# A change to a kernel

A Trainium2 kernel in raw Bass. Each change is traced through the code before it is run; then its result is given, and at the end why.

## The inputs

From the reference program:

~~~python
kernel_name = 'mk_conv_preact_d2_conv_nchw256_38b39b'
~~~

The reference program's inputs, by name, type and shape:

~~~text
x: float32 [8, 256, 64, 64]
L0_conv_w_qkv: float32 [768, 256]
L0_conv_w_kg: float32 [36, 192]
L0_conv_b_kg: float32 [36]
L0_conv_alpha: float32 []
L0_conv_beta: float32 []
L0_conv_w_proj: float32 [256, 256]
L1_conv_w_off: float32 [27, 256, 3, 3]
L1_conv_b_off: float32 [27]
L1_conv_w: float32 [256, 256, 3, 3]
~~~

## The kernel

This version passes the check below. Parts that the changes do not touch are left out, as marked.

~~~python
from contextlib import ExitStack
import concourse.bass as bass
from concourse import mybir
F32 = mybir.dt.float32
U32 = mybir.dt.uint32
I32 = mybir.dt.int32
BF16 = mybir.dt.bfloat16
ALU = mybir.AluOpType
ACT = mybir.ActivationFunctionType
AX = mybir.AxisListType
P = 128
C = 256
H = W = 64
L = H * W
CH = 512
NCH = L // CH
RO = 8
EW = W + 2
EH = H + 1
NE = EW * EH
NX = 8
NG = 10
NV = 6
NBANK = 6
NE_BUF = 8
NVT = 13
UNITS = NCH * 9
PAIRS = 2 * UNITS
LEAD = 30
LEAST = 4
BURST = 3
FIRST = 4
PROJ = 2
ADD = 2
LAST = 8
HOP = 3
NFIRST, NCONST = 9, 8
NST, ST = 6, 4
WEIGHT = {"st1": 5, "n.aggr": 2, "n.mean": 1, "n.dev": 4, "n.var": 1, "n.root": 1, "n.fin": 2,
          "qkv": 6, "s": 5, "ext": 6, "lt": 3, "soft.max": 5, "soft.mix": 9, "soft.turn": 3, "sel": 5, "pv": 8,
          "proj": 7, "proj.end": 8, "tp": 7, "om": 7, "ot": 4, "w.pos": 5, "w.mix": 11}
class Rotation:
    def __init__(self, n):
        self.idle = [(k, None) for k in range(n)]
        self.place, self.before, self.turn, self.fills = {}, {}, {}, {}
        self.count, self.filled = [0] * n, [0] * n
    def take(self, use):
        k, before = self.idle.pop(0)
        self.count[k] += 1
        self.filled[k] += use[0] != "lg"
        self.place[use], self.before[use] = k, before
        self.turn[use], self.fills[use] = self.count[k], self.filled[k]
    def give(self, use):
        self.idle.append((self.place[use], use))
def alternate(*streams):
    streams = list(streams)
    while streams:
        for g in list(streams):
            step = next(g, "end")
            if step == "end":
                streams.remove(g)
            else:
                yield step
def order_of_steps(NB):
    IDLE = ("idle",)
    have_kv, have_x1 = set(), set()
    offsets_run = [False]
    def hop(n):
        for _ in range(n):
            yield IDLE
    def norm(j, b):
        if j == 1:
            yield ("n.aggr", j, b)
            yield from hop(HOP)
        for kind in ("n.mean", "n.dev", "n.var", "n.root", "n.fin"):
            yield (kind, j, b)
            yield from hop(HOP)
    def stats1(b):
        for c in range(NCH):
            yield ("st1", b, c)
            if b > 0 and NCH * b + c + NST < NCH * NB:
                yield ("st1.load", *divmod(NCH * b + c + NST, NCH))
        yield ("st1.aggr", b)
    def qkv(b, c):
        yield ("xn", b, c)
        for n in range(8):
            yield ("qkv", b, c, n)
        have_kv.add((b, c))
        yield ("qkv.end", b, c)
    def scores(b, c):
        for bank in range(2):
            while bank == 1 and c + 1 < NCH and (b, c + 1) not in have_kv:
                yield IDLE
            for hp in range(2):
                yield ("s", b, c, bank, hp)
            yield IDLE
            yield ("ext", b, c, bank)
        yield ("lg.out", b, c)
        yield ("lt", b, c)
    def mix(b, c):
        alone = HOP if c == NCH - 1 else 0
        for kind in ("soft.max", "soft.exp", "soft.mix", "soft.turn", "soft.out"):
            yield (kind, b, c)
            yield from hop(alone)
        while c > 0 and (b, c - 1) not in have_x1:
            yield IDLE
        for hp in range(2):
            for bank in range(2):
                yield ("sel", b, c, bank, hp)
            yield from hop(1 + alone)
            yield ("pv", b, c, hp)
    def project(b, c):
        for _ in range(PROJ):
            yield IDLE
        for oh in range(2):
            yield ("proj", b, c, oh)
            for _ in range(ADD - 1):
                yield IDLE
        have_x1.add((b, c))
        yield ("proj.end", b, c)
    def first_scores(b):
        for _ in range(FIRST):
            yield IDLE
        yield from alternate(scores(b, 0), qkv(b, 1))
    def begin():
        for c in range(NCH):
            yield ("load_x", 0, c)
        yield from stats1(0)
        yield ("fold",)
        yield ("setup",)
        yield from norm(0, 0)
        yield ("load_late",)
        for n in range(NST):
            yield ("st1.load", 1, n)
        yield from qkv(0, 0)
        yield from first_scores(0)
    def layer0(b):
        for c in range(NCH):
            if b > 0 and c + 3 < NCH:
                yield ("load_x", b, c + 3)
            now = [mix(b, c)]
            if c + 2 < NCH:
                now.append(qkv(b, c + 2))
            if c + 1 < NCH:
                now.append(scores(b, c + 1))
            if c > 0:
                now.append(project(b, c - 1))
            if b == 0 and c + 1 < NB:
                now.append(stats1(c + 1))
            yield from alternate(*now)
        if b == 0:
            yield from alternate(hop(LAST), norm(0, 1))
        else:
            yield from hop(LAST)
        yield from project(b, NCH - 1)
        yield from norm(1, b)
        yield IDLE
    def offsets(b, c):
        if c + 1 < NCH:
            yield ("pd", b, c + 1)
        yield ("tp", b, c)
        for jj in range(3):
            yield ("om", b, c, jj)
        yield ("om.out", b, c)
        if b + 1 < NB and 1 <= c <= 3:
            yield ("load_x", b + 1, c - 1)
    def weights(b, c):
        yield ("ot", b, c)
        yield ("w.pos", b, c)
        yield ("w.exp", b, c)
        yield ("w.mix", b, c)
    def offset_phase(b):
        before = iter(())
        yield ("pd", b, 0)
        yield from hop(HOP)
        for c in range(NCH):
            beside = [qkv(b + 1, 0)] if c == NCH - 2 and b + 1 < NB else []
            yield from alternate(offsets(b, c), before, *beside)
            before = weights(b, c)
        yield from alternate(before, first_scores(b + 1) if b + 1 < NB else iter(()))
    def front(b):
        offsets_run[0] = False
        yield from layer0(b)
        offsets_run[0] = True
        yield from offset_phase(b)
        offsets_run[0] = False
    steps = list(begin())
    n = len(steps)
    steps += list(front(0))
    weigh = lambda s: max(WEIGHT.get(s[0], 0), LEAST)
    total = sum(weigh(s) for s in steps[n:] if s[0][:3] != "st1")
    for b in range(NB):
        fr = front(b + 1) if b + 1 < NB else iter(())
        done = 0
        def fill(n, done):
            step = 0
            while done < LEAD + n * total // (4 * UNITS) and step < BURST * total // (4 * UNITS):
                s = next(fr, None)
                if s is None:
                    break
                steps.append(s)
                step += weigh(s)
                done += weigh(s)
            return done
        def scale(m):
            if m < PAIRS:
                steps.append(("scale", b, m, not offsets_run[0]))
        steps.append(("gather", b, 0, NG))
        scale(0)
        scale(1)
        done = fill(0, done)
        for m in range(PAIRS):
            steps.append(("lerp", b, m))
            done = fill(2 * m + 1, done)
            steps.append(("turn", b, m - 1))
            if m > 0:
                steps.append(("gather", b, 2 * (m - 1) + NG, 2 * m + NG))
            scale(m + 2)
            done = fill(2 * m + 2, done)
        steps.append(("turn", b, PAIRS - 1))
        steps.append(("conv.end", b))
        steps.extend(fr)
    return steps
def rotations(steps):
    banks, prods = Rotation(NBANK), Rotation(NE_BUF)
    for s in steps:
        kind = s[0]
        b = s[2] if kind[:2] == "n." else s[1] if len(s) > 1 else 0
        g = b * NCH + s[2] if len(s) > 2 and kind[:2] != "n." else 0
        if kind in ("n.mean", "n.var"):
# ... lines 231 to 244 left out
        elif kind in ("s", "sel"):
# ... lines 246 to 273 left out
            if s[3] == 1:
                banks.give(("pj", g, 0))
            banks.take(("pj", g, s[3]))
        elif kind == "proj.end":
            banks.give(("pj", g, 1))
        elif kind == "tp":
            for i in range(3):
                banks.take(("tp", g, i))
        elif kind == "om":
            if s[3] == 0:
                for i in range(3):
                    banks.give(("tp", g, i))
                    prods.take(("tt", g, i))
                banks.take(("om", g))
        elif kind == "om.out":
            banks.give(("om", g))
            for i in range(3):
                prods.give(("tt", g, i))
        elif kind == "ot":
            banks.take(("ot", g))
        elif kind == "w.pos":
            banks.give(("ot", g))
        elif kind == "turn":
            if s[2] >= 0:
# ... lines 298 to 300 left out
TILES = (((1, 1, 5, 0), (2, 3, 7, 4)), ((-1, 0, 1, 0), (0, 0, 3, 1), (3, 5, 8, 4), (4, 7, 8, 7)))
OWN, BORDER = 0, 1
PLACES = ((1, 4, 1), (0, 4, 3))
ROWS = (((2, 2, 1), (1, 2, 3)), ((0, 6, 1), (0, 5, 2)))
def columns(ap, four, r):
    first, outer, inner = four
    return bass.AP(ap.tensor, ap.offset + W * first + r, [ap.ap[0], (W * outer, 2), (W * inner, 2), (3, (W + 2 - r) // 3)])
def runs(g):
    slot = 4 * g % NVT
    n = min(4, NVT - slot)
    return [(0, slot, n)] + ([(n, 0, 4 - n)] if n < 4 else [])
def scale_counts(steps):
    out, n = {}, {True: 0, False: 0}
    for s in steps:
        if s[0] == "scale":
            for i in range(2):
                n[s[3]] += 1
                out[2 * (s[1] * PAIRS + s[2]) + i] = (s[3], n[s[3]])
    return out
def build(nc, x, wqk, wv, wn, wkx, bkg, alpha, beta, wproj, woff, boff, wconv,
          ident, g8, selx, selp, band, selo, base, out):
    NB = x.shape[0]
    steps = order_of_steps(NB)
    banks, prods = rotations(steps)
    scaled = scale_counts(steps)
    ctx = ExitStack()
    with ctx:
        def sb(name, shape, dt=F32):
            return ctx.enter_context(nc.sbuf_tensor(name, shape, dt))
        def sem(name):
            return ctx.enter_context(nc.semaphore(name))
# ... lines 332 to 336 left out
        s_ident = sb("s_ident", [P, P])
# ... lines 338 to 349 left out
        X = [sb(f"X{i}", [P, 2, CH]) for i in range(NX)]
        R = sb("R", [P, 2, CH])
        XN = sb("XN", [P, 2, CH])
        KP = [sb(f"KP{i}", [P, 2, RO + 2, EW]) for i in range(3)]
        VP = sb("VP", [P, NVT, C + 36])
        QB = [sb(f"QB{i}", [P, 2, CH]) for i in range(2)]
        CB = sb("CB", [P, 16, 32], BF16)
        G = [sb(f"G{i}", [P, 1024]) for i in range(NG)]
        V = [sb(f"V{i}", [P, C]) for i in range(NV)]
        VT = [sb(f"VT{i}", [P, 2, CH]) for i in range(2)]
        IDX = [sb(f"IDX{i}", [P, 32 * 9], U32) for i in range(2)]
        WT = [sb(f"WT{i}", [P, 32 * 9, 4]) for i in range(2)]
        st1 = sb("st1", [P, 2, 8, 6])
# ... lines 363 to 368 left out
        gn2 = [sb(f"gn2_{i}", [P, 3, 2]) for i in range(2)]
        E = [sb(f"E{i}", [P, CH]) for i in range(NE_BUF)]
        ACX = sb("ACX", [P, 5 * C])
        AC = ACX[:, 0:2 * CH].rearrange("p (h n) -> p h n", h=2)
        LS = sb("LS", [P, CH])
        CT = ACX[:, 4 * C:5 * C].bitcast(BF16)
        sm = sb("sm", [P, 3, 16])
        SC = sb("SC", [P, 432])
        sd, se, sk = SC[:, 0:144], SC[:, 144:288], SC[:, 288:432]
        OM = LS
# ... lines 379 to 381 left out
        ps = [ctx.enter_context(nc.psum_tensor(f"ps{i}", [P, CH], F32)) for i in range(8)]
        CV = ps[0:2]
        BK = ps[2:8]
        WN = [G[1][:, :].rearrange("p (m i) -> p m i", i=C), G[2][:, 0:2 * C].rearrange("p (m i) -> p m i", i=C)]
        WK = G[3][:, 0:216].rearrange("p (m k) -> p m k", k=36)
        X1 = [nc.dram_tensor(f"x1_{i}", [P, 2, W * H], F32, kind="Internal").ap() for i in range(2)]
        T = [nc.dram_tensor(f"table{i}", [NE, 512], F32, kind="Internal").ap() for i in range(2)]
        d_first, d_const = sem("d_first"), sem("d_const")
        d_woff, d_wconv = sem("d_woff"), sem("d_wconv")
        d_zero = sem("d_zero")
# ... lines 392 to 394 left out
        d_t = [sem(f"d_t{i}") for i in range(NE_BUF)]
# ... lines 396 to 401 left out
        folded = sem("folded")
        conv = sem("conv")
        xn_done = sem("xn_done")
        root = sem("root")
        soft_exp = sem("soft_exp")
        fill = sem("fill")
        mask_exp = sem("mask_exp")
        act_scale = sem("act_scale")
        kv_zero = sem("kv_zero")
        setup = sem("setup")
        st1_done = sem("st1_done")
        aggr = [sem(f"aggr{j}") for j in range(2)]
        st2_done = sem("st2_done")
        nrm = sem("nrm")
        soft = sem("soft")
        kernel_done = sem("kernel_done")
        edge = sem("edge")
# ... lines 419 to 423 left out
        SOFT, WTS, NRM = 9, 19, 5
        def filled(use):
            return full[banks.place[use]], banks.fills[use]
        def freed(use):
            return free[banks.place[use]], banks.turn[use]
        def need_bank(e, use):
            if banks.turn[use] > 1:
                e.wait_ge(free[banks.place[use]], banks.turn[use] - 1)
        def need_prod(e, use):
            before = prods.before[use]
            if before is None:
                return
            if before[0] == "s":
                e.wait_ge(logit, 2 * before[1] + before[2] + 1)
            elif before[0] == "sel":
                e.wait_ge(*filled(("pv", before[1], before[3] // 2)))
            else:
                need_rows(e, prods.place[use], before[1])
        def kernels_by(g):
            return sum(3 * len(runs(n)) for n in range(g + 1))
        def kv_view(g):
            return KP[g % 3]
        def k_view(g):
            return KP[g % 3][:, :, :, :].rearrange("p h r w -> p h (r w)")[:, :, 0:CH]
        def chunk_of(t, c):
            return t.rearrange("(h p) n -> p h n", p=P)[:, :, c * CH:(c + 1) * CH]
        def need_kv_slot(e, b, c):
            g = b * NCH + c
            if c >= 3:
                e.wait_ge(*filled(("s", g - 2, 1, 3)))
            elif b > 0:
                e.wait_ge(*filled(("om", g - 3)))
            else:
                e.wait_ge(kv_zero, 3)
        def need_pd_slot(e, b, c):
            g = b * NCH + c
            if c >= 3:
                e.wait_ge(*filled(("om", g - 3)))
            else:
                e.wait_ge(*filled(("s", b * NCH + NCH - 1, 1, 3)))
        def edges_by(b, c):
            return 5 * b + (2, 3, 4, 4, 4, 4, 4, 5)[c]
        def need_rows(e, k, g):
            n = sum(v == k and key[0] == "tt" and key[1] <= g for key, v in prods.place.items())
            if n > 0:
                e.wait_ge(d_t[k], 32 * n)
        def norm_parts(j, b):
            if j == 1:
                return 2 + b, mv, gnt, gn2[b % 2]
            part = slice(0, 2) if b == 0 else slice(2, 2 * NB)
            return b, mv1[:, part, :], gnt1[:, :, part], gn1[:, :, part]
        def stat_place(b, c):
            n = NCH * (b - 1) + c
            return n % NST, n // NST
        def unit(u):
            return divmod(u, 9)
        block = ctx.enter_context(nc.Block())
        @block.sync
        def _(e):
            for c in range(NCH):
                e.dma_start(X[c][:, :, :], chunk_of(x[0, :, :], c)).then_inc(d_x[c], 16)
            for dst, src in ((s_g8[:, :], g8),
# ... lines 486 to 488 left out
                             (s_wv[:, :, 0:C], wv.rearrange("(h p) o -> p h o", p=P))):
                e.dma_start(dst, src).then_inc(d_first, 16)
            e.dma_start(row[0:1, 0:36], bkg).then_inc(d_first, 16)
            e.dma_start(row[0:1, 36:63], boff).then_inc(d_first, 16)
            e.dma_start(row[0:1, 63:64], alpha).then_inc(d_first, 16)
            e.dma_start(row[0:1, 64:65], beta).then_inc(d_first, 16)
            for dst, src in ((s_wqk[:, :, :], wqk.rearrange("(h p) o -> p h o", p=P)),
                             (s_ident[:, :], ident), (s_selx[:, :, :], selx), (s_band[:, :, :], band.bitcast(BF16)),
                             (s_selp[:, :, :], selp.bitcast(BF16)),
                             (s_wproj[:, :, :], wproj.rearrange("(h p) o -> p h o", p=P)),
                             (s_selo[:, :], selo), (s_base[:, :, :], base)):
                e.dma_start(dst, src).then_inc(d_const, 16)
            e.wait_ge(setup, 1)
            for i in range(2):
                e.dma_start(T[i][0:EW, 0:C], G[0][0:EW, 0:C]).then_inc(d_zero, 16)
                e.dma_start(T[i][(EH - 1) * EW:EH * EW, C:2 * C], G[0][0:EW, 0:C]).then_inc(d_zero, 16)
            for s in steps:
                kind = s[0]
                if kind == "load_late":
                    e.dma_start(s_woff[:, :, :, :], woff.rearrange("(h p) t o -> p h t o", p=P)).then_inc(d_woff, 16)
                    e.dma_start(s_wconv[:, :, :, :], wconv.rearrange("(h p) t o -> p h t o", p=P)).then_inc(d_wconv, 16)
                elif kind == "st1.load":
# ... lines 511 to 515 left out
                elif kind == "load_x" and s[1] > 0:
                    b, c = s[1:]
                    e.wait_ge(fill, (b - 1) * NCH + min(c + 2, NCH))
                    e.wait_ge(d_s[c], 16 * b)
                    e.dma_start(X[c][:, :, :], chunk_of(x[b, :, :], c)).then_inc(d_x[c], 16)
                elif kind == "proj.end":
                    b, c = s[1:]
                    e.wait_ge(*freed(("pj", b * NCH + c, 1)))
                    if b > 1:
                        e.wait_ge(d_r, 16 * ((b - 2) * NCH + c + 1))
                    e.dma_start(X1[b % 2][:, :, c * CH:(c + 1) * CH], X[c][:, :, :]).then_inc(d_s[c], 16)
                elif kind == "om.out":
                    b, c = s[1:]
                    g = b * NCH + c
                    if b > 1:
                        e.wait_ge(lerp[2], 2 * PAIRS * (b - 1))
                    for i in range(3):
                        e.wait_ge(*freed(("tp", g, i)))
                        k = prods.place["tt", g, i]
                        for half in range(2):
                            pos = (RO * c + 1 - half) * EW + 176 * i
                            dst = T[b % 2][pos:pos + 176, half * C:(half + 1) * C].rearrange("(a p) c -> p a c", p=88)
                            e.dma_start(dst, E[k][0:88, :].rearrange("p (a c) -> p a c", c=C)).then_inc(d_t[k], 16)
                elif kind in ("turn", "conv.end"):
                    b, m = s[1], s[2] if kind == "turn" else PAIRS
                    u, pair = divmod(m, 2)
                    c, t = unit(u)
                    if kind == "conv.end" or (t == 1 and pair == 1 and u > 8):
                        done = b * NCH + (c - 1 if kind == "turn" else NCH - 1)
                        e.wait_ge(resid, 2 * (done + 1))
                        e.dma_start(chunk_of(out[b, :, :], done % NCH), R[:, :, :]).then_inc(d_o, 16)
                    if kind == "turn" and t == 4 and pair == 0:
                        g = b * NCH + c
# ... lines 549 to 551 left out
                        e.dma_start(R[:, :, :], X1[b % 2][:, :, c * CH:(c + 1) * CH]).then_inc(d_r, 16)
            e.wait_ge(d_o, 16 * NB * NCH)
        @block.gpsimd
        def _(e):
# ... lines 556 to 559 left out
            for s in steps:
                kind = s[0]
                if kind == "gather":
                    b, lo, hi = s[1:]
                    for n in range(lo, min(hi, 2 * PAIRS)):
                        u, i = divmod(n, 4)
                        c, t = unit(u)
                        a = 2 * PAIRS * b + n
                        col = (4 * c + i) * 9 + t
                        if n == 0:
                            e.wait_ge(d_zero, 64)
                            e.wait_ge(st1_done, 16 * NB)
                            for k in range(NE_BUF):
                                need_rows(e, k, NCH * (b + 1) - 1)
                        if n % 36 == 0:
                            e.wait_ge(wts, WTS * (b * NCH + c + 1))
                        if a >= NG:
# ... lines 577 to 581 left out
        def _(e):
            e.wait_ge(d_first, 16 * NFIRST)
            def contract(oh, b, u):
                c, t = unit(u)
                g = b * NCH + c
                U = b * UNITS + u
# ... lines 588 to 593 left out
                for h in range(2):
                    mm = e.matmul(CV[oh][:, :], s_wconv[:, h, t, oh * P:(oh + 1) * P], VT[U % 2][:, h, :],
                                  start=(t == 0 and h == 0), stop=(t == 8 and h == 1))
                mm.then_inc(conv, 1)
            for s in steps:
                kind = s[0]
                if kind in ("n.mean", "n.var"):
# ... lines 601 to 604 left out
                    if kind == "n.mean":
                        e.wait_ge(aggr[j], 2 * (b + 1) if j == 1 or b == 0 else 2 * NB)
                    else:
                        e.wait_ge(nrm, NRM * k + 3)
                    src = stat[:, :, 0] if kind == "n.mean" else tmp[:, 2, :]
                    e.matmul(BK[banks.place[use]][:, 0:dst.shape[2]], s_g8[:, :], src, start=True, stop=True).then_inc(filled(use)[0], 1)
                elif kind == "fold":
                    for h in range(2):
                        for m in range(6):
                            mm = e.matmul(BK[banks.place["fold", 0]][:, 36 * h:36 * h + 36], WN[m // 4][:, m % 4, h * P:(h + 1) * P],
                                          WK[:, m, :], start=(m == 0), stop=(m == 5))
                    mm.then_inc(filled(("fold", 0))[0], 1)
                elif kind == "qkv":
                    b, c, n = s[1:]
# ... lines 619 to 629 left out
                    for h in range(2):
# ... lines 631 to 633 left out
                        else:
                            mm = e.matmul(bank[:, 0:C + 36], XN[:, h, (n - 4) * P:(n - 3) * P], s_wv[:, h, :],
                                          start=(h == 0), stop=(h == 1))
                    mm.then_inc(filled(use)[0], 1)
                elif kind == "s":
                    b, c, bank, hp = s[1:]
# ... lines 640 to 648 left out
                    for v in tiles:
                        t, lo, hi, at = v
                        for h in heads:
# ... lines 652 to 656 left out
                            if v is tiles[-1]:
                                mm.then_inc(filled(use)[0], 1)
                elif kind == "ext":
                    b, c, bank = s[1:]
# ... lines 661 to 667 left out
                    for of in (OWN, BORDER):
                        for r in range(3):
                            for h in range(4):
                                mm = e.matmul(columns(BK[banks.place["lg", g]][32 * h:32 * h + 32, :], ROWS[bank][of], r),
                                              s_selx[:, 2 * r + of, :],
                                              columns(E[prods.place["s", g, bank, h]][:, :], PLACES[of], r),
                                              start=False, stop=(bank == 1 and of == BORDER and r == 2))
                    mm.then_inc(logit, 1)
                elif kind == "lt":
                    g = s[1] * NCH + s[2]
# ... lines 678 to 680 left out
                    for i in range(4):
                        mm = e.transpose(BK[banks.place[use]][:, P * i:P * i + P], LS[:, P * i:P * i + P], s_ident[:, :])
                    mm.then_inc(filled(use)[0], 1)
                elif kind == "soft.turn":
                    g = s[1] * NCH + s[2]
                    use = ("cb", g)
                    if g == 0:
                        e.wait_ge(setup, 2)
                    e.wait_ge(soft, SOFT * (g + 1))
                    need_bank(e, use)
                    cbb = BK[banks.place[use]][:, :].bitcast(BF16)
                    for i in range(4):
                        mm = e.transpose(cbb[:, P * i:P * i + P], CB[:, 4 * i:4 * i + 4, :].rearrange("p h k -> p (h k)"), s_idb[:, :])
                    mm.then_inc(filled(use)[0], 1)
                elif kind == "sel":
                    b, c, bank, hp = s[1:]
# ... lines 697 to 702 left out
                    for of in (OWN, BORDER):
                        for r in range(3):
                            for h in heads:
# ... lines 706 to 709 left out
                                if of == BORDER and r == 2:
                                    mm.then_inc(filled(use)[0], 1)
                elif kind == "pv":
                    b, c, hp = s[1:]
# ... lines 714 to 719 left out
                    for t, lo, hi in ((0, 0, 3), (2, 3, 7), (4, 7, 8), (-1, 0, 1), (1, 1, 5), (3, 5, 8)) if c + 1 < NCH else (
# ... lines 721 to 725 left out
                        for h in (2 * hp, 2 * hp + 1):
                            mm = e.matmul(BK[banks.place[use]][64 * (h % 2):64 * (h % 2) + 64, W * lo:W * hi],
                                          VP[:, (4 * g + t) % NVT, 64 * h:64 * h + 64],
                                          E[prods.place["sel", g, bank, h]][:, W * at:W * (at + hi - lo)],
                                          start=(t == 0), stop=(t == 3 and lo == 5))
                    mm.then_inc(filled(use)[0], 1)
                elif kind == "proj":
                    b, c, oh = s[1:]
# ... lines 734 to 738 left out
                    for h in range(2):
                        mm = e.matmul(BK[banks.place[use]][:, :], s_wproj[:, h, oh * P:(oh + 1) * P], AC[:, h, :],
                                      start=(h == 0), stop=(h == 1))
                    mm.then_inc(filled(use)[0], 1)
                elif kind == "tp":
                    b, c = s[1:]
                    g = b * NCH + c
                    e.wait_ge(fill, g + 1)
                    e.wait_ge(edge, edges_by(b, c))
                    flat = kv_view(g)[:, :, :, :].rearrange("p h r w -> p h (r w)")
                    for i in range(3):
                        use = ("tp", g, i)
                        need_bank(e, use)
                        for a in range(2):
                            for h in range(2):
                                pos = EW + 88 * (2 * i + a)
                                mm = e.transpose(BK[banks.place[use]][0:88, (2 * a + h) * P:(2 * a + h + 1) * P],
                                                 flat[:, h, pos:pos + 88], s_ident[:, :])
                        mm.then_inc(filled(use)[0], 1)
                elif kind == "om":
                    b, c, jj = s[1:]
                    g = b * NCH + c
                    use = ("om", g)
                    if jj == 0:
                        need_bank(e, use)
                        if g == 0:
                            e.wait_ge(d_woff, 16)
                    for n in range(8 * jj, min(8 * jj + 8, 16)):
                        tap, h = divmod(n, 2)
                        ky, kx = divmod(tap, 3)
                        q = n % 4
# ... lines 770 to 777 left out
                    if jj == 2:
                        mm.then_inc(filled(use)[0], 1)
                elif kind == "ot":
                    g = s[1] * NCH + s[2]
                    use = ("ot", g)
                    e.wait_ge(*freed(("om", g)))
                    need_bank(e, use)
                    for i in range(4):
                        mm = e.matmul(BK[banks.place[use]][:, 27 * i:27 * i + 27], OM[:, P * i:P * i + P], s_selo[:, :],
                                      start=True, stop=True)
                    mm.then_inc(filled(use)[0], 1)
                elif kind == "turn" and s[2] >= 0:
                    b, m = s[1:]
                    u, pair = divmod(m, 2)
                    M = b * PAIRS + m
# ... lines 793 to 799 left out
                    for n in range(2):
                        for h in range(2):
                            mm = e.transpose(BK[banks.place[use]][:, 2 * P * h + P * n:2 * P * h + P * n + P],
                                             V[(2 * M + n) % NV][:, h * P:(h + 1) * P], s_ident[:, :])
                    mm.then_inc(filled(use)[0], 1)
                elif kind == "conv.end":
                    b = s[1]
# ... lines 807 to 810 left out
        def _(e):
            def evacuate(g, n):
                use = ("qkv", g, n)
                src = BK[banks.place[use]]
                e.wait_ge(*filled(use))
                if n < 2:
                    if n == 0 and g > 1:
                        e.wait_ge(*filled(("s", g - 2, 1, 3)))
                    dst, view = QB[g % 2][:, n, :], src[:, :]
                elif n < 4:
                    if n == 2:
                        need_kv_slot(e, *divmod(g, NCH))
                    dst, view = k_view(g)[:, n % 2, :], src[:, :]
                else:
                    if n == 4 and g > 2:
                        e.wait_ge(*filled(("pv", g - 3, 1)))
                    dst, view = VP[:, (4 * g + n - 4) % NVT, :], src[:, 0:C + 36]
                e.activation(dst, view, ACT.Copy).then_inc(freed(use)[0], 1)
            for s in steps:
                kind = s[0]
# ... lines 831 to 835 left out
                elif kind == "xn":
# ... lines 837 to 839 left out
                    if c == 0:
                        e.wait_ge(nrm, NRM * (1 if b == 0 else 2))
                    if g > 0:
                        e.wait_ge(*filled(("qkv", g - 1, 7)))
# ... lines 844 to 851 left out
                elif kind == "lg.out":
# ... lines 853 to 857 left out
                    elif g > 0:
                        e.wait_ge(*filled(("ot", g - 1)))
                    e.activation(LS[:, :], BK[banks.place[use]][:, :], ACT.Copy).then_inc(freed(use)[0], 1)
                elif kind == "soft.exp":
                    g = s[1] * NCH + s[2]
                    e.wait_ge(*freed(("lt", g)))
                    e.activation(se[:, :], sd[:, :], ACT.Exp).then_inc(soft_exp, 1)
                elif kind == "soft.out":
# ... lines 866 to 869 left out
                    if g > 0:
                        e.wait_ge(*filled(("sel", g - 1, 1, 3)))
                    e.activation(CT[:, :], BK[banks.place[use]][:, :].bitcast(BF16)[:, 0:CH], ACT.Copy).then_inc(freed(use)[0], 1)
                elif kind == "pv":
                    b, c, hp = s[1:]
# ... lines 875 to 877 left out
                    if g > 0 and hp == 0:
                        e.wait_ge(*filled(("pj", g - 1, 1)))
                    e.activation(AC[:, hp, :], BK[banks.place[use]][:, :], ACT.Copy).then_inc(freed(use)[0], 1)
                elif kind == "pd":
                    b, c = s[1:]
                    g = b * NCH + c
                    gn = gn2[b % 2]
                    PD = kv_view(g)
                    if c == 0:
                        e.wait_ge(nrm, NRM * (3 + b))
                    need_pd_slot(e, b, c)
                    for h in range(2):
# ... lines 890 to 893 left out
                            rows.append((c + 1, slice(RO + 1, RO + 2), slice(0, 1)))
                        for cc, to, of in rows:
                            a = e.activation(
                                PD[:, h, to, 1:W + 1], X[cc][:, h, :].rearrange("p (r w) -> p r w", w=W)[:, of, :],
                                ACT.Identity, bias=gn[:, 2, h:h + 1], scale=gn[:, 1, h:h + 1])
                    a.then_inc(fill, 1)
                elif kind == "om" and s[3] == 0:
                    b, c = s[1:3]
                    g = b * NCH + c
                    for i in range(3):
                        use = ("tp", g, i)
                        e.wait_ge(*filled(use))
                        need_prod(e, ("tt", g, i))
                        e.activation(E[prods.place["tt", g, i]][0:88, :], BK[banks.place[use]][0:88, :], ACT.Copy).then_inc(freed(use)[0], 1)
                elif kind == "om.out":
                    b, c = s[1:]
                    g = b * NCH + c
                    use = ("om", g)
                    e.wait_ge(*filled(use))
                    if c > 0:
                        e.wait_ge(*filled(("ot", g - 1)))
                    else:
                        e.wait_ge(*filled(("lt", g + NCH - 1)))
                    e.activation(OM[:, :], BK[banks.place[use]][:, :], ACT.Copy).then_inc(freed(use)[0], 1)
                elif kind == "w.exp":
                    g = s[1] * NCH + s[2]
                    e.wait_ge(*freed(("ot", g)))
                    e.activation(pq[:, :, :], pm[:, :, :], ACT.Exp, scale=-1.0).then_inc(mask_exp, 1)
                elif kind == "scale" and s[3]:
                    b, m = s[1:3]
# ... lines 924 to 927 left out
                    for i in range(2):
# ... lines 929 to 931 left out
                        e.activation(G[a % NG][:, 0:C], G[a % NG][:, 0:C], ACT.Copy,
                                     scale=WT[b % 2][:, col, 0:1]).then_inc(act_scale, 1)
                elif kind == "turn" and s[2] >= 0:
                    b, m = s[1:]
                    M = b * PAIRS + m
                    u, pair = divmod(m, 2)
                    U = b * UNITS + u
# ... lines 939 to 942 left out
                    e.activation(VT[U % 2][:, :, 2 * P * pair:2 * P * (pair + 1)],
                                 BK[banks.place[use]][:, :].rearrange("p (h n) -> p h n", h=2), ACT.Copy).then_inc(freed(use)[0], 1)
        @block.vector
        def _(e):
# ... lines 947 to 949 left out
            def by_head(ap):
                return ap.rearrange("p (a k) -> p a k", a=16)
            def each(ap16):
                return ap16.unsqueeze(2).broadcast_to([P, 16, 9])
            def banded(use, bank, lo, hi):
                e.wait_ge(*filled(use))
                need_prod(e, use)
                at = slice(W * lo, W * hi)
                unit_of = E[prods.place[use]]
                if use[0] == "s" and lo > 0:
                    e.memset(unit_of[:, 0:W * lo], 0.0)
                if use[0] == "s" and hi < RO:
                    e.memset(unit_of[:, W * hi:CH], 0.0)
                e.tensor_tensor(unit_of[:, at], BK[banks.place[use]][:, at], s_band[:, bank, at], ALU.mult).then_inc(freed(use)[0], 1)
            def dynamic_kernels(g):
                e.wait_ge(*freed(("qkv", g, 7)))
                if g == 0:
                    e.wait_ge(setup, 4)
                e.wait_ge(soft, SOFT * g)
                for first, slot, n in runs(g):
                    src = VP[:, slot:slot + n, C:C + 36].rearrange("p t (h k) -> p t h k", h=4)
                    dst = sk[:, 36 * first:36 * (first + n)].rearrange("p (t h k) -> p t h k", t=n, h=4)
                    bias = s_ab[:, :].rearrange("p (h k) -> p h k", h=4).unsqueeze(1).broadcast_to([P, n, 4, 9])
                    for part, to, of in ((slice(64, 128), slice(0, 9), slice(0, 9)), (slice(0, 64), slice(0, 6), slice(3, 9)),
                                         (slice(0, 64), slice(6, 9), slice(0, 3))):
                        e.tensor_tensor(dst[part, :, :, to], src[part, :, :, of], bias[part, :, :, of], ALU.add).then_inc(kernel_done, 1)
            def add_projection(b, c, oh):
                use = ("pj", b * NCH + c, oh)
                e.wait_ge(*filled(use))
                e.tensor_tensor(X[c][:, oh, :], BK[banks.place[use]][:, :], X[c][:, oh, :], ALU.add).then_inc(freed(use)[0], 1)
            def add_residual(g, oh):
                c = g % NCH
                last = (g // NCH) * UNITS + 9 * c + 8
                e.wait_ge(conv, 2 * last + oh + 1)
                if oh == 0:
                    e.wait_ge(d_r, 16 * (g + 1))
                e.tensor_tensor(R[:, oh, :], CV[oh][:, :], R[:, oh, :], ALU.add).then_inc(resid, 1)
            for s in steps:
                kind = s[0]
                if kind == "st1":
# ... lines 990 to 999 left out
                    for h in range(2):
                        e.bn_stats(st1[:, h, c, :], src[:, h, :]).then_inc(st1_done, 1)
                elif kind == "st1.aggr":
                    b = s[1]
                    e.wait_ge(st1_done, 16 * (b + 1))
                    for h in range(2):
                        e.bn_aggr(mv1[:, 2 * b + h, :], st1[:, h, :, :].rearrange("p a b -> p (a b)")).then_inc(aggr[0], 1)
                elif kind == "setup":
                    e.wait_ge(d_const, 16 * NCONST)
                    e.tensor_copy(s_idb[:, :], s_ident[:, :]).then_inc(setup, 1)
                    e.wait_ge(bcast, 3)
                    e.tensor_scalar(s_ab[:, :], s_ab[:, :], s_al[:, 0:1], None, ALU.mult).then_inc(setup, 1)
# ... lines 1012 to 1100 left out
                elif kind == "pd":
                    b, c = s[1:]
                    PD = kv_view(b * NCH + c)
# ... lines 1104 to 1164 left out
                elif kind == "lerp":
# ... lines 1166 to 1168 left out
                    M = b * PAIRS + m
# ... lines 1170 to 1262 left out
def kernel(**inputs):
# ... lines 1264 to 1269 left out
    args = {n: nc.dram_tensor(f"in_{n}", a.shape, mybir.dt.from_np(a.dtype), kind="ExternalInput").ap()
            for n, a in arrays.items()}
    out = nc.dram_tensor("out", (nb, C, L), F32, kind="ExternalOutput").ap()
# ... lines 1273 to 1276 left out
~~~

## The check

Each version is built for the chip and then run in the instruction-level simulator with its race detector on. The run must end, and the outputs must be finite and agree with the reference within bounds. A version can fail by a data race, a semaphore race, a deadlock, NaN or inf, wrong values, a read of memory that it has not written, or a refusal by the build. The simulator fills memory that was never written with NaN and refuses most reads of bytes that still belong to an earlier tile. The race detector takes semaphore waits and drains, with what follows from them, as order. Queue order serves between TensorE's matmuls and transposes, except in the row-tile case below; on another engine it does not order a compute instruction's write after an earlier compute instruction's read, whatever the distance. It also counts as data races, when nothing orders them, two engines on one PSUM bank and 32-partition quadrant, reads included; two matmuls from different row tiles of one tiling mode into one bank and quadrant; and two Pool instructions in which different Q7 cores both read or both write the same 16 partitions, the cores being counted from each operand's start partition. A wait on an engine's compute instruction covers its earlier compute instructions. Most reads of SBUF or PSUM bytes last written under another tensor's name are refused, padding included.

## Change 1, to the kernel above

~~~diff
--- before.py
+++ after.py
@@ -1,4 +1,5 @@
 from contextlib import ExitStack
+from itertools import chain
 import concourse.bass as bass
 from concourse import mybir
 F32 = mybir.dt.float32
@@ -34,11 +35,13 @@
 ADD = 2
 LAST = 8
 HOP = 3
+CHAIN = 5
+OFFSETS = 400
 NFIRST, NCONST = 9, 8
 NST, ST = 6, 4
 WEIGHT = {"st1": 5, "n.aggr": 2, "n.mean": 1, "n.dev": 4, "n.var": 1, "n.root": 1, "n.fin": 2,
           "qkv": 6, "s": 5, "ext": 6, "lt": 3, "soft.max": 5, "soft.mix": 9, "soft.turn": 3, "sel": 5, "pv": 8,
-          "proj": 7, "proj.end": 8, "tp": 7, "om": 7, "ot": 4, "w.pos": 5, "w.mix": 11}
+          "proj": 7, "proj.end": 8, "tx": 3, "tp": 4, "tp.out": 3, "om": 7, "ot": 4, "w.pos": 5, "w.mix": 11}
 class Rotation:
     def __init__(self, n):
         self.idle = [(k, None) for k in range(n)]
@@ -63,7 +66,7 @@
                 yield step
 def order_of_steps(NB):
     IDLE = ("idle",)
-    have_kv, have_x1 = set(), set()
+    have_kv, have_x1, have_w = set(), set(), set()
     offsets_run = [False]
     def hop(n):
         for _ in range(n):
@@ -99,15 +102,17 @@
         yield ("lt", b, c)
     def mix(b, c):
         alone = HOP if c == NCH - 1 else 0
+        if c == 0:
+            yield from hop(CHAIN)
         for kind in ("soft.max", "soft.exp", "soft.mix", "soft.turn", "soft.out"):
             yield (kind, b, c)
-            yield from hop(alone)
+            yield from hop(CHAIN if kind == "soft.mix" and c in (0, NCH - 2) else 2 * CHAIN if kind == "soft.mix" and alone else alone)
         while c > 0 and (b, c - 1) not in have_x1:
             yield IDLE
         for hp in range(2):
             for bank in range(2):
                 yield ("sel", b, c, bank, hp)
-            yield from hop(1 + alone)
+            yield from hop(2 + alone)
             yield ("pv", b, c, hp)
     def project(b, c):
         for _ in range(PROJ):
@@ -155,10 +160,18 @@
         yield from project(b, NCH - 1)
         yield from norm(1, b)
         yield IDLE
+    def table(b):
+        yield ("tx", b, 0)
+        yield ("tx", b, 1)
+        yield from hop(HOP)
+        for c in range(NCH):
+            yield ("tp", b, c)
+            yield ("tp.out", b, c)
+            if c + 2 < NCH:
+                yield ("tx", b, c + 2)
     def offsets(b, c):
         if c + 1 < NCH:
             yield ("pd", b, c + 1)
-        yield ("tp", b, c)
         for jj in range(3):
             yield ("om", b, c, jj)
         yield ("om.out", b, c)
@@ -169,28 +182,35 @@
         yield ("w.pos", b, c)
         yield ("w.exp", b, c)
         yield ("w.mix", b, c)
-    def offset_phase(b):
+        have_w.add((b, c))
+    def first_offsets(b):
+        yield from alternate(table(b), chain([("pd", b, 0)], hop(HOP)))
+        yield from offsets(b, 0)
+        yield from weights(b, 0)
+    def rest_of_offsets(b):
         before = iter(())
-        yield ("pd", b, 0)
-        yield from hop(HOP)
-        for c in range(NCH):
+        for c in range(1, NCH):
             beside = [qkv(b + 1, 0)] if c == NCH - 2 and b + 1 < NB else []
             yield from alternate(offsets(b, c), before, *beside)
             before = weights(b, c)
         yield from alternate(before, first_scores(b + 1) if b + 1 < NB else iter(()))
     def front(b):
-        offsets_run[0] = False
-        yield from layer0(b)
-        offsets_run[0] = True
-        yield from offset_phase(b)
-        offsets_run[0] = False
+        if b > 0:
+            offsets_run[0] = True
+            yield from rest_of_offsets(b - 1)
+            offsets_run[0] = False
+        if b < NB:
+            yield from layer0(b)
+            offsets_run[0] = True
+            yield from first_offsets(b)
+            offsets_run[0] = False
     steps = list(begin())
     n = len(steps)
     steps += list(front(0))
     weigh = lambda s: max(WEIGHT.get(s[0], 0), LEAST)
-    total = sum(weigh(s) for s in steps[n:] if s[0][:3] != "st1")
+    total = OFFSETS + sum(weigh(s) for s in steps[n:] if s[0][:3] != "st1")
     for b in range(NB):
-        fr = front(b + 1) if b + 1 < NB else iter(())
+        fr = front(b + 1)
         done = 0
         def fill(n, done):
             step = 0
@@ -202,12 +222,17 @@
                 step += weigh(s)
                 done += weigh(s)
             return done
-        def scale(m):
+        def scale(m, done):
             if m < PAIRS:
+                while (b, m // 18) not in have_w:
+                    s = next(fr)
+                    steps.append(s)
+                    done += weigh(s)
                 steps.append(("scale", b, m, not offsets_run[0]))
+            return done
         steps.append(("gather", b, 0, NG))
-        scale(0)
-        scale(1)
+        done = scale(0, done)
+        done = scale(1, done)
         done = fill(0, done)
         for m in range(PAIRS):
             steps.append(("lerp", b, m))
@@ -215,7 +240,7 @@
             steps.append(("turn", b, m - 1))
             if m > 0:
                 steps.append(("gather", b, 2 * (m - 1) + NG, 2 * m + NG))
-            scale(m + 2)
+            done = scale(m + 2, done)
             done = fill(2 * m + 2, done)
         steps.append(("turn", b, PAIRS - 1))
         steps.append(("conv.end", b))
@@ -277,18 +302,18 @@
         elif kind == "proj.end":
             banks.give(("pj", g, 1))
         elif kind == "tp":
-            for i in range(3):
+            for i in range(2):
                 banks.take(("tp", g, i))
+        elif kind == "tp.out":
+            for i in range(2):
+                banks.give(("tp", g, i))
+                prods.take(("tt", g, i))
+                prods.give(("tt", g, i))
         elif kind == "om":
             if s[3] == 0:
-                for i in range(3):
-                    banks.give(("tp", g, i))
-                    prods.take(("tt", g, i))
                 banks.take(("om", g))
         elif kind == "om.out":
             banks.give(("om", g))
-            for i in range(3):
-                prods.give(("tt", g, i))
         elif kind == "ot":
             banks.take(("ot", g))
         elif kind == "w.pos":
@@ -405,6 +430,7 @@
         root = sem("root")
         soft_exp = sem("soft_exp")
         fill = sem("fill")
+        tx_done = sem("tx_done")
         mask_exp = sem("mask_exp")
         act_scale = sem("act_scale")
         kv_zero = sem("kv_zero")
@@ -466,7 +492,7 @@
         def need_rows(e, k, g):
             n = sum(v == k and key[0] == "tt" and key[1] <= g for key, v in prods.place.items())
             if n > 0:
-                e.wait_ge(d_t[k], 32 * n)
+                e.wait_ge(d_t[k], 64 * n)
         def norm_parts(j, b):
             if j == 1:
                 return 2 + b, mv, gnt, gn2[b % 2]
@@ -500,8 +526,11 @@
                 e.dma_start(dst, src).then_inc(d_const, 16)
             e.wait_ge(setup, 1)
             for i in range(2):
-                e.dma_start(T[i][0:EW, 0:C], G[0][0:EW, 0:C]).then_inc(d_zero, 16)
-                e.dma_start(T[i][(EH - 1) * EW:EH * EW, C:2 * C], G[0][0:EW, 0:C]).then_inc(d_zero, 16)
+                rows = T[i].rearrange("(y x) c -> y x c", x=EW)
+                e.dma_start(rows[0, :, 0:C], G[0][0:EW, 0:C]).then_inc(d_zero, 16)
+                e.dma_start(rows[EH - 1, :, C:2 * C], G[0][0:EW, 0:C]).then_inc(d_zero, 16)
+                e.dma_start(rows[:, 0, :], G[0][0:EH, 0:2 * C]).then_inc(d_zero, 16)
+                e.dma_start(rows[:, EW - 1, :], G[0][0:EH, 0:2 * C]).then_inc(d_zero, 16)
             for s in steps:
                 kind = s[0]
                 if kind == "load_late":
@@ -524,18 +553,20 @@
                     if b > 1:
                         e.wait_ge(d_r, 16 * ((b - 2) * NCH + c + 1))
                     e.dma_start(X1[b % 2][:, :, c * CH:(c + 1) * CH], X[c][:, :, :]).then_inc(d_s[c], 16)
-                elif kind == "om.out":
+                elif kind == "tp.out":
                     b, c = s[1:]
                     g = b * NCH + c
                     if b > 1:
                         e.wait_ge(lerp[2], 2 * PAIRS * (b - 1))
-                    for i in range(3):
+                    rows = T[b % 2].rearrange("(y x) c -> y x c", x=EW)
+                    for i in range(2):
                         e.wait_ge(*freed(("tp", g, i)))
                         k = prods.place["tt", g, i]
                         for half in range(2):
-                            pos = (RO * c + 1 - half) * EW + 176 * i
-                            dst = T[b % 2][pos:pos + 176, half * C:(half + 1) * C].rearrange("(a p) c -> p a c", p=88)
-                            e.dma_start(dst, E[k][0:88, :].rearrange("p (a c) -> p a c", c=C)).then_inc(d_t[k], 16)
+                            for r in range(2):
+                                y = RO * c + 4 * i + r + 1 - half
+                                e.dma_start(rows[y:y + 3:2, 1:W + 1, half * C:(half + 1) * C].rearrange("a w c -> w a c"),
+                                            E[k][W * r:W * r + W, :].rearrange("p (a c) -> p a c", c=C)).then_inc(d_t[k], 16)
                 elif kind in ("turn", "conv.end"):
                     b, m = s[1], s[2] if kind == "turn" else PAIRS
                     u, pair = divmod(m, 2)
@@ -567,7 +598,7 @@
                         a = 2 * PAIRS * b + n
                         col = (4 * c + i) * 9 + t
                         if n == 0:
-                            e.wait_ge(d_zero, 64)
+                            e.wait_ge(d_zero, 128)
                             e.wait_ge(st1_done, 16 * NB)
                             for k in range(NE_BUF):
                                 need_rows(e, k, NCH * (b + 1) - 1)
@@ -743,23 +774,22 @@
                 elif kind == "tp":
                     b, c = s[1:]
                     g = b * NCH + c
-                    e.wait_ge(fill, g + 1)
-                    e.wait_ge(edge, edges_by(b, c))
-                    flat = kv_view(g)[:, :, :, :].rearrange("p h r w -> p h (r w)")
-                    for i in range(3):
+                    e.wait_ge(tx_done, g + 1)
+                    for i in range(2):
                         use = ("tp", g, i)
                         need_bank(e, use)
                         for a in range(2):
                             for h in range(2):
-                                pos = EW + 88 * (2 * i + a)
-                                mm = e.transpose(BK[banks.place[use]][0:88, (2 * a + h) * P:(2 * a + h + 1) * P],
-                                                 flat[:, h, pos:pos + 88], s_ident[:, :])
+                                mm = e.transpose(BK[banks.place[use]][:, (2 * a + h) * P:(2 * a + h + 1) * P],
+                                                 QB[c % 2][:, h, (2 * i + a) * P:(2 * i + a + 1) * P], s_ident[:, :])
                         mm.then_inc(filled(use)[0], 1)
                 elif kind == "om":
                     b, c, jj = s[1:]
                     g = b * NCH + c
                     use = ("om", g)
                     if jj == 0:
+                        e.wait_ge(fill, g + 1)
+                        e.wait_ge(edge, edges_by(b, c))
                         need_bank(e, use)
                         if g == 0:
                             e.wait_ge(d_woff, 16)
@@ -814,8 +844,10 @@
                 src = BK[banks.place[use]]
                 e.wait_ge(*filled(use))
                 if n < 2:
-                    if n == 0 and g > 1:
+                    if n == 0 and g % NCH > 1:
                         e.wait_ge(*filled(("s", g - 2, 1, 3)))
+                    elif n == 0 and g > 1:
+                        e.wait_ge(*filled(("tp", g - 2, 1)))
                     dst, view = QB[g % 2][:, n, :], src[:, :]
                 elif n < 4:
                     if n == 2:
@@ -897,14 +929,27 @@
                                 PD[:, h, to, 1:W + 1], X[cc][:, h, :].rearrange("p (r w) -> p r w", w=W)[:, of, :],
                                 ACT.Identity, bias=gn[:, 2, h:h + 1], scale=gn[:, 1, h:h + 1])
                     a.then_inc(fill, 1)
-                elif kind == "om" and s[3] == 0:
-                    b, c = s[1:3]
-                    g = b * NCH + c
-                    for i in range(3):
+                elif kind == "tx":
+                    b, c = s[1:]
+                    g = b * NCH + c
+                    gn = gn2[b % 2]
+                    if c == 0:
+                        e.wait_ge(nrm, NRM * (3 + b))
+                    if c < 2:
+                        e.wait_ge(*filled(("s", b * NCH + NCH - 1, 1, 3)))
+                    else:
+                        e.wait_ge(*filled(("tp", g - 2, 1)))
+                    for h in range(2):
+                        a = e.activation(QB[c % 2][:, h, :], X[c][:, h, :], ACT.Identity, bias=gn[:, 2, h:h + 1], scale=gn[:, 1, h:h + 1])
+                    a.then_inc(tx_done, 1)
+                elif kind == "tp.out":
+                    b, c = s[1:]
+                    g = b * NCH + c
+                    for i in range(2):
                         use = ("tp", g, i)
                         e.wait_ge(*filled(use))
                         need_prod(e, ("tt", g, i))
-                        e.activation(E[prods.place["tt", g, i]][0:88, :], BK[banks.place[use]][0:88, :], ACT.Copy).then_inc(freed(use)[0], 1)
+                        e.activation(E[prods.place["tt", g, i]][:, :], BK[banks.place[use]][:, :], ACT.Copy).then_inc(freed(use)[0], 1)
                 elif kind == "om.out":
                     b, c = s[1:]
                     g = b * NCH + c
~~~

### Trace

1. Hunks in order.
- Import `chain`; constants `CHAIN`, `OFFSETS`; weights for `tx`, `tp`, `tp.out`.
- `mix`: more idle steps.
- New `table(b)`; `offsets` loses `tp`; `first_offsets` and `rest_of_offsets` split the phase; `front(b)` starts with batch b-1's remaining offsets.
- `scale` pulls steps until `have_w` holds the chunk.
- Rotations: `tp` takes two banks, `tp.out` gives them and takes and gives two `tt` slots.
- New semaphore `tx_done`; `need_rows` counts 64 per use.
- Sync: four zero DMAs per table, counted to 128; table stores go by image row from `E`.
- PE: `tp` transposes `QB`; `om` gets the `fill` and `edge` waits.
- ACT: guard on `QB` in `evacuate`; new `tx`; `tp.out` copies 128 partitions.

2. `mix`, `CHAIN`. Idle steps delay `soft.*`, `sel` and `pv` relative to scores and qkv. Could `Rotation.take` meet an empty list? For prods, one bank of scores takes 4 and one `hp` of `sel` takes 4, within 8. For banks the lines that give `lt`, `s` and `cb` are left out, so the total cannot be formed; nothing printed shows an overflow.

3. `have_w`. `PAIRS` = 144 and `m // 18` runs 0..7, 18 pairs being 9 units of 2. `weights` adds its key only when resumed past `w.mix`. Could `next(fr)` raise at the end of the last batch? For chunk 7 the resumption would end `fr`, but `scale` of m=126 comes after about 250 fills, which allow 30 + 250/288 of `total`. The rest of the offsets is far smaller than `total`, so `fill`, with `next(fr, None)`, has drained it. Closed.

4. Deadlock between gathers and weights. Pool waits `wts >= WTS * (b*NCH + c + 1)` at n = 36c. `scale(18c)` is emitted only after `weights(b, c)`, and `lerp` 18c follows it. Thus neither ACT nor DVE reaches a consumer of those gathers before the weights steps. No cycle is seen.

5. `QB` ownership. `tx` c=0,1 wait for `("s", 8b+7, 1, 3)`, the last reading score; c=2 waits for `("tp", g-2, 1)`, the last transpose of that buffer. c=7 writes QB[1] after tp 5. On return, `evacuate` at g=8 waits tp 6 (QB[0]) and g=9 waits tp 7 (QB[1]); g=10 returns to the score of 8. PE matmuls complete in order, so each wait covers earlier reads. Closed.

6. `X[c]` under `tx`. The next batch's `load_x` waits `fill` for at least `pd` 1. `table` is exhausted before `offsets(b, 0)` issues `pd` 1, so that `fill` increment follows all eight `tx` on ACT's strict FIFO. `nrm` at c=0 covers `gn` and X for later trips. The bias and scale operands are those `pd` already uses.

7. PE `tp`: `wait_ge(tx_done, g + 1)`; one increment per chunk, after both halves. It writes all 128 partitions and 512 columns of each bank, and ACT copies exactly that into `E`. Does `om` still see its padded rows? It now holds the removed `fill` and `edge` waits itself. Closed.

8. `tt` slots. After `layer0`, no score or `sel` slot should be held, so chunks use slots in rotation: 16 uses over 8 slots. The next user of a slot waits 64 per use; `2 halves * 2 r * 16` = 64. Two uses of one chunk do not share a slot with eight idle, so `need_rows` does not wait for its own store.

9. Store coordinates. Block 2i+a holds rows 4i+2a+r at partition 64r+w. The destination is y = 8c+4i+r+1-half for a=0, and y+2 for a=1. First: c=0, half=1, i=r=0 gives rows 0 and 2. Last: c=7, half=0, i=r=1 gives y=62, slice 62:65:2, rows 62 and 64 of `EH` = 65. In bounds, and it agrees with the former `(RO*c+1-half)*EW`. Columns are 1..64, so no store meets the zeros of the border columns; the left half's stores take rows 1..64 and the right half's rows 0..63, so none meets the zeros of row 0 (left half) or row 64 (right half).

10. Zero DMAs: contents. `rows[:, 0, :]` reads `G[0][0:65, 0:512]`, while before only columns 0..255 were read. Who writes 256..511? The DVE lines after its `def` are left out, so the width of the zeroing cannot be read; `WN` and `WK` lie in G[1] to G[3]. This stays open as a lesser risk.

11. Zero DMAs: destinations. For one table:
`rows[0, :, 0:C]` writes y=0, x=0..65, columns 0..255.
`rows[EH - 1, :, C:2 * C]` writes y=64, x=0..65, columns 256..511.
`rows[:, 0, :]` writes x=0, y=0..64, columns 0..511.
`rows[:, EW - 1, :]` writes x=65, y=0..64, columns 0..511.
Do two of them name the same bytes? At (0,0), columns 0..255 are written by the first and the third; (0,65) by the first and fourth; (64,0) and (64,65), columns 256..511, by the second and third or fourth. Each overlap is 1 KiB, four per table.

12. Is there an order between them? All eight are issued back to back after `e.wait_ge(setup, 1)`, each with `.then_inc(d_zero, 16)`, and the only `d_zero` wait printed is Pool's `wait_ge(d_zero, 128)` later. The Trainium skill's DMA page says two DMAs through the same engine or queue are not ordered; only the completion semaphore orders them. In the old code, rows 0 and 64 of different column halves were disjoint, and the padded stores did not meet them. If every byte is zero the values agree, yet two unordered writes to one DRAM range remain, on every schedule.

13. Table reuse: `lerp[2] >= 2*PAIRS*(b-1)` holds stores of batch b until batch b-2's gathers are consumed. Pool waits all `d_t` before the first gather. Closed.

14. Weighing. Buffers, slots, counts and coordinates of the new table path close. The certain finding is the four corner overlaps per table among unordered zero DMAs, present at the start of every run. The unseen width of `G[0]`'s zeroing and bank capacity rank below. The forecast is a data race in DRAM, with doubt whether two writes from one queue with equal values are counted.

Verdict before the run: it fails with a data race (chance of passing: 42 in 100).

### Result

The version failed with a data race.

~~~text
RaceCondition: Single-core race (core 0)
WRITE(table0) without proper synchronization with prior op WRITE(table0) that updates d_zero to 16, but this WRITE only waited on d_zero >= 0. Both are SDMA packets (numbered per (queue, engine) ring, over the whole run, in the order their producers registered them): prior is packets on HWDGE queue of SP (qSPDynamicHW) engines 0,1,2,3,4,5,6,7,8,9,10 (#25 on engine 0); current is packets on HWDGE queue of SP (qSPDynamicHW) engines 0,1,2,3,4,5,6,7,8,9,10,11,12 (#27 on engine 0): same ring (engine 0), but no packet from #25 up to (not including) #27 carries DMB or WB, and a bit on the later packe [cut]
Prior Instruction I-78 :  SP DMACopy wait:S[setup]>=1 out=[dt.float32@table0_set:[[512, 66], [1, 256]]] in=[dt.float32@G0_set:[[1024, 66], [1, 256]]] queue=qSPDynamicHW mode=Copy oob_is_err=True cce_op=AluOpType.bypass single_packet=False ant_dge_precooked=True  update:S[d_zero]+=16
Current Instruction I-80 :  SP DMACopy out=[dt.float32@table0_set:[[33792, 65], [1, 512]]] in=[dt.float32@G0_set:[[1024, 65], [1, 512]]] queue=qSPDynamicHW mode=Copy oob_is_err=True cce_op=AluOpType.bypass single_packet=False ant_dge_precooked=True  update:S[d_zero]+=16
~~~

## Trying a fix

Steps 11 and 12 found it. I-78 is `rows[0, :, 0:C]`, I-80 is `rows[:, 0, :]`; they meet at corner (0,0) of table0 with no `d_zero` wait between them. The repair must give each corner one writer, so both row DMAs shrink to x=1..64.

~~~diff
--- before.py
+++ after.py
@@ -528,6 +528,6 @@
             for i in range(2):
                 rows = T[i].rearrange("(y x) c -> y x c", x=EW)
-                e.dma_start(rows[0, :, 0:C], G[0][0:EW, 0:C]).then_inc(d_zero, 16)
-                e.dma_start(rows[EH - 1, :, C:2 * C], G[0][0:EW, 0:C]).then_inc(d_zero, 16)
+                e.dma_start(rows[0, 1:W + 1, 0:C], G[0][0:W, 0:C]).then_inc(d_zero, 16)
+                e.dma_start(rows[EH - 1, 1:W + 1, C:2 * C], G[0][0:W, 0:C]).then_inc(d_zero, 16)
                 e.dma_start(rows[:, 0, :], G[0][0:EH, 0:2 * C]).then_inc(d_zero, 16)
                 e.dma_start(rows[:, EW - 1, :], G[0][0:EH, 0:2 * C]).then_inc(d_zero, 16)
~~~

The two column DMAs still cover x=0 and x=65 in full, corners included, and the row DMAs now stop short of them, so the four writes of a table are disjoint and still fill its border. The count stays at eight DMAs, 128 on `d_zero`. The remaining doubt is the unprinted zeroing of `G[0]`: if it stops at column 255, the column DMAs read memory that was never written. Bank capacity is settled by the build having reached the run. Chance of passing: 77 in 100.

The patched version passed the check.

The run confirms that the patched version passes the simulator's check; it was not run on a chip. The patch cures the fault: the writes are disjoint, no wait is added and no part of the change is given up. "The repair must give each corner one writer" is too strong: a `d_zero` completion wait between the row and column writes would also order them.

## Why change 1 failed

The deciding rule comes from the Trainium skill's DMA page: where two DMAs write the same bytes, only a completion semaphore orders the writes, on one queue as on several. Before the change, the two border-row writes of a table named different rows and halves, and its stores took rows 1 to 64 of the left half and 0 to 63 of the right, so the zero writes overlapped nothing.

Only the checker objects, very likely: both writers copy zeros from `G[0]` (its zeroing is left out), and Pool waits for `d_zero` 128 before gathering, so either order leaves the same bytes.

The trace in hindsight. Steps 11 and 12 decided it and hold: the corners listed by coordinates, then the absence of any `d_zero` wait between the DMAs. Step 10's doubt about columns 256 to 511 of `G[0]` is settled for the simulator: the patched version still reads `G[0][0:EH, 0:2 * C]` there and passes. Step 14's doubt whether equal-valued writes from one queue count is settled too: they do. Steps 2 and 8 rested partly on left-out rotation lines, and step 13 on left-out increments of `lerp[2]`; the pass of the patched version, which keeps those lines, found no fault in them.

To carry over. When DMAs that fill border rows are joined by DMAs that fill border columns, list the corner elements that each destination names: two HWDGE DMAs that write the same bytes, on one queue or on several, need a completion wait between them or disjoint ranges, and this checker reports them even where both write zeros.
